# A change to a kernel

A Trainium2 kernel in raw Bass. Each change is traced through the code before it is run; then its result is given, and at the end why.

## The inputs

From the reference program:

~~~python
kernel_name = 'mk_vit_tower_d1_tok_img1024_r4_d382f7'
~~~

The reference program's inputs, by name, type and shape:

~~~text
x: float32 [16, 3, 96, 96]
L0_tok_W: float32 [256, 768]
L0_tok_b: float32 [256]
L0_attn_ln1_w: float32 [256]
L0_attn_ln1_b: float32 [256]
L0_attn_ln2_w: float32 [256]
L0_attn_ln2_b: float32 [256]
L0_attn_att_tmk: float32 [1, 1, 256]
L0_attn_att_tmv: float32 [1, 1, 256]
L0_attn_att_tmr: float32 [1, 1, 256]
L0_attn_time_decay: float32 [256]
L0_attn_time_first: float32 [256]
L0_attn_Wk: float32 [256, 256]
L0_attn_Wv: float32 [256, 256]
L0_attn_Wr: float32 [256, 256]
L0_attn_Wo: float32 [256, 256]
L0_attn_ffn_tmk: float32 [1, 1, 256]
L0_attn_ffn_tmr: float32 [1, 1, 256]
L0_attn_Wkey: float32 [1024, 256]
L0_attn_Wrec: float32 [256, 256]
L0_attn_Wval: float32 [256, 1024]
L0_ffn_w_gate: float32 [768, 256]
L0_ffn_w_up: float32 [768, 256]
L0_ffn_w_down: float32 [256, 768]
~~~

## The kernel

This version passes the check below. Parts that the changes do not touch are left out, as marked.

~~~python
import concourse.bass as bass
from concourse import mybir
from contextlib import ExitStack
P = 128
D = 256
FB = D // P
IMGS, TOK = 16, 36
NT = IMGS * TOK
PATCH = 3 * 16 * 16
PK = PATCH // P
WARM = 9
WARM1 = 12
WARM2 = 18
# ... lines 14 to 16 left out
CH = 2
CI = IMGS // CH
CT = NT // CH
TP = TOK + 1
HK = 1024 // P
FF = 768
FK = FF // P
# ... lines 24 to 30 left out
LN_EPS = 1e-5
# ... lines 32 to 40 left out
def build(nc, patches_d, vecs_d, wtok_d, wk_d, wv_d, wr_d, wo_d, wrec_d, wkey_d, wval_d, wgate_d, wup_d,
# ... lines 42 to 46 left out
    AX = mybir.AxisListType
    ctx = ExitStack()
    with ctx:
        def sb(name, *shape, dtype=fp32):
            return ctx.enter_context(nc.sbuf_tensor(name, list(shape), dtype))
        def sem(name):
            return ctx.enter_context(nc.semaphore(name))
        front = sb("front", P, PK * (NT + D))
        patches = front[:, 0:PK * NT].rearrange("p (c k t) -> p c k t", c=CH, k=PK)
        wtok = front[:, PK * NT:PK * (NT + D)].rearrange("p (k n) -> p k n", k=PK)
        hidden = front[:, 0:HK * NT].rearrange("p (k t) -> p k t", t=NT)
        vecs = sb("vecs", P, len(VECS), FB)
        wk, wv, wr, wo, wrec = (sb(n, P, FB, D) for n in ("wk", "wv", "wr", "wo", "wrec"))
        wkey = sb("wkey", P, FB, HK * P)
        wval = sb("wval", P, HK, D)
        ffn_raw = sb("ffn_raw", P, 3, FF * D // P)
        ffn_int = sb("ffn_int", P, FF * D // P, dtype=int16)
        ffn_hi = sb("ffn_hi", P, 3, FF * D // P, dtype=fp16)
        ffn_lo = sb("ffn_lo", P, 3, FF * D // P, dtype=fp16)
# ... lines 66 to 69 left out
        ident = sb("ident", P, P)
        mean_w = sb("mean_w", P, P)
        eps1 = sb("eps1", P, 1)
# ... lines 73 to 78 stand in the diff
        wrow = sb("wrow", P, 3, FK)
        wrinv = sb("wrinv", P, 3, FK)
        h = sb("h", P, CH, FB, CT)
        dev = sb("dev", P, CH, FB, CT)
        sq = sb("sq", P, CH, FB, CT)
        lnr = sb("lnr", P, CH, 2, CT)
        x0 = sb("x0", P, CH, FB, CT)
        hn = sb("hn", P, CH, FB * CI, TP)
        dm, xk, xv, xr, tmp = (sb(n, P, CH, FB, CT) for n in ("dm", "xk", "xv", "xr", "tmp"))
# ... lines 88 to 115 left out
        gate_f, sig_f = rows(xk), rows(xv)
        up_f, silu_f = ((rows(tmp)[:, 0, :], rows(tmp)[:, 1, :], rows(dm)[:, 0, :]),
                        (rows(xr)[:, 0, :], rows(xr)[:, 1, :], rows(dm)[:, 1, :]))
# ... lines 119 to 121 left out
        mx = sb("mx", P, 5, FK)
# ... lines 123 to 130 left out
        ps = ctx.enter_context(nc.psum_tensor("ps", [P, 8, 512], fp32))
        names = (["in_patch0_%d" % j for j in range(PIECES)] + ["in_wtok%d" % j for j in range(PIECES)]
                 + ["in_patch1"] + ["in_" + n for n in (
            "vecs", "wk", "wv", "wr", "wo", "wrec", "wkey", "wval", "ffn0", "ffn1", "ffn2")] + ["stored"])
# ... lines 135 to 140 stand in the diff
        wt_done, wt_hi_ready, wt_lo_ready = sem("wt_done"), sem("wt_hi_ready"), sem("wt_lo_ready")
        (tok_done, mean_done, var_done, k_done, v_done, r_done, o_done, rec_done, key_done, val_done) = (
            sem(n) for n in ("tok_done", "mean_done", "var_done", "k_done", "v_done", "r_done", "o_done",
                             "rec_done", "key_done", "val_done"))
        gate_done, up_done, down_done = sem("gate_done"), sem("up_done"), sem("down_done")
        h_ready, dev_ready, sq_ready, ln_ready, rstd_ready = (
            sem(n) for n in ("h_ready", "dev_ready", "sq_ready", "ln_ready", "rstd_ready"))
        h_dve_ready, dev_half_ready, sq_half_ready, fold_ready = (
            sem(n) for n in ("h_dve_ready", "dev_half_ready", "sq_half_ready", "fold_ready"))
        norm_ready, x0_ready, hn_ready, dm_ready, mix_ready = (
            sem(n) for n in ("norm_ready", "x0_ready", "hn_ready", "dm_ready", "mix_ready"))
        kp_ready, v_ready, abs_ready, ea_ready, soft_ready, logsig_ready, sig_r_ready = (
            sem(n) for n in ("kp_ready", "v_ready", "abs_ready", "ea_ready", "soft_ready", "logsig_ready",
                             "sig_r_ready"))
        pp_ready, first_ready, arg0_ready, arg1_ready, diff_ready, exp01_ready, gain_ready = (
            sem(n) for n in ("pp_ready", "first_ready", "arg0_ready", "arg1_ready", "diff_ready", "exp01_ready",
                             "gain_ready"))
        ev_ready, weight_ready, value_ready, den_ready, bonus_ready, num_ready = (
# ... lines 159 to 166 stand in the diff
                             "fac_ready", "scale_ready"))
        gate_f_ready, sig_f_ready, up_f_ready, silu_f_ready, silu_pool_ready, prod_pool_ready = (
            sem(n) for n in ("gate_f_ready", "sig_f_ready", "up_f_ready", "silu_f_ready", "silu_pool_ready",
                             "prod_pool_ready"))
        mxup_ready, mxsilu_ready = sem("mxup_ready"), sem("mxsilu_ready")
        xq_ready, xhi_ready, xlo_ready = sem("xq_ready"), sem("xhi_ready"), sem("xlo_ready")
        gate_ready, up_ready = sem("gate_ready"), sem("up_ready")
        gq_ready, sig_ready, sigq_ready, silu_ready = (
            sem(n) for n in ("gq_ready", "sig_ready", "sigq_ready", "silu_ready"))
        gq0_ready, uq_pool_ready, up_f5_ready, tq_pool_ready, tq0_ready, oq0_ready = (
            sem(n) for n in ("gq0_ready", "uq_pool_ready", "up_f5_ready", "tq_pool_ready", "tq0_ready",
                             "oq0_ready"))
        tq_ready, uq_ready, prod_ready, oq_ready, ohi_ready, olo_ready, out_sc_ready, out_ready = (
            sem(n) for n in ("tq_ready", "uq_ready", "prod_ready", "oq_ready", "ohi_ready", "olo_ready",
                             "out_sc_ready", "out_ready"))
        def cols(t, c):
            return t[:, c, :, :]
        def imgs(t, c, b=None):
            if b is None:
                return t[:, c, :, :].rearrange("p b (i t) -> p (b i) t", t=TOK)
            return t[:, c, b, :].rearrange("p (i t) -> p i t", t=TOK)
        def now(t, c, b=None):
            return t[:, c, :, 1:TP] if b is None else t[:, c, b * CI:(b + 1) * CI, 1:TP]
        def before(t, c, b=None):
# ... lines 191 to 193 left out
        def bank(n, count=1):
            return ps[:, n, 0:CT] if count == 1 else ps[:, n:n + count, 0:CT]
        def twice(ap):
            return ap.unsqueeze(1).to_broadcast([P, FB, CT])
# ... lines 198 to 206 stand in the diff
        block = ctx.enter_context(nc.Block())
        @block.sync
        def _(sp):
            for j in range(PIECES):
                s = slice(j * PK // PIECES, (j + 1) * PK // PIECES)
                sp.dma_start(wtok[:, s, :], wtok_d[:, s, :]).then_inc(dma["in_wtok%d" % j], 16)
                sp.dma_start(patches[:, 0, s, :], patches_d[:, 0, s, :]).then_inc(dma["in_patch0_%d" % j], 16)
            sp.dma_start(ffn_raw[:, 0, :], wgate_d).then_inc(dma["in_ffn0"], 16)
            sp.dma_start(patches[:, 1, :, :], patches_d[:, 1, :, :]).then_inc(dma["in_patch1"], 16)
            sp.dma_start(wk[:, :, :], wk_d).then_inc(dma["in_wk"], 16)
            sp.dma_start(wv[:, :, :], wv_d).then_inc(dma["in_wv"], 16)
            sp.dma_start(wr[:, :, :], wr_d).then_inc(dma["in_wr"], 16)
            sp.dma_start(wo[:, :, :], wo_d).then_inc(dma["in_wo"], 16)
            sp.dma_start(wrec[:, :, :], wrec_d).then_inc(dma["in_wrec"], 16)
            sp.dma_start(wkey[:, :, :], wkey_d).then_inc(dma["in_wkey"], 16)
            sp.dma_start(wval[:, :, :], wval_d).then_inc(dma["in_wval"], 16)
            for i, w in ((1, wup_d), (2, wdown_d)):
                sp.dma_start(ffn_raw[:, i, :], w).then_inc(dma["in_ffn%d" % i], 16)
            for c in range(CH):
                for m in range(FB):
                    sp.wait_ge(out_ready, FB * c + m + 1)
                    sp.dma_start(out_d[:, m, c * CT:(c + 1) * CT], x0[:, c, m, :])\
# ... lines 229 to 272 left out
        def _(act):
# ... lines 274 to 278 left out
            def embed(c, b):
                act.wait_ge(tok_done, FB * c + b + 1)
                act.activation(h[:, c, b, :], bank(TOKB[c] + b), ACT.Identity,
                               bias=tok_b[:, b:b + 1]).then_inc(h_ready, 1)
            def square(n, c):
                if (n, c) in HALVED:
                    act.wait_ge(dev_half_ready, HALVED.index((n, c)) + 1)
                    act.activation(sq[:, c, 0, :], dev[:, c, 0, :], ACT.Square).then_inc(sq_half_ready, 1)
                    act.wait_ge(dev_ready, CH * n + c + 1)
                    act.activation(sq[:, c, 1, :], dev[:, c, 1, :], ACT.Square).then_inc(sq_ready, 1)
                else:
                    act.wait_ge(dev_ready, CH * n + c + 1)
                    act.activation(cols(sq, c), cols(dev, c), ACT.Square).then_inc(sq_ready, 1)
            def rstd(n, c):
                act.wait_ge(var_done, CH * n + c + 1)
                t = lnr[:, c, 0, :]
                act.activation(t, bank(VAR[n][c]), ACT.Ln, bias=eps1[:, :]).then_inc(ln_ready, 1)
                if n == 0:
                    act.activation(lnr[:, c, 1, :], bank(VAR[n][c]), ACT.Ln, bias=eps2[:, :],
                                   scale=1.0 + LN_EPS).then_inc(ln_ready, 1)
                    t = lnr[:, c, :, :]
                    act.wait_ge(ln_ready, 2 * (c + 1))
                else:
                    act.wait_ge(ln_ready, 2 * CH + CH * (n - 1) + c + 1)
                act.activation(t, t, ACT.Exp, scale=-0.5).then_inc(rstd_ready, 1)
            def key_out(c):
                act.wait_ge(k_done, c + 1)
                act.activation(kp[:, c, :, 1:TP].rearrange("p (b i) t -> p b i t", b=FB),
                               bank(KB[c], 2).rearrange("p b (i t) -> p b i t", t=TOK), ACT.Copy).then_inc(kp_ready, 1)
# ... lines 308 to 316 stand in the diff
                act.activation(cols(ea, c), bank((RB, RECB)[n][c], 2), ACT.Abs).then_inc(abs_ready, 1)
            def soft_exp(n, c):
                act.wait_ge(abs_ready, CH * n + c + 1)
                act.activation(cols(ea, c), cols(ea, c), ACT.Exp, scale=-1.0).then_inc(ea_ready, 1)
            def soft_log(n, c):
                act.wait_ge(ea_ready, CH * n + c + 1)
                act.activation(cols(ea, c), cols(ea, c), ACT.Ln, bias=1.0).then_inc(soft_ready, 1)
            def sigmoid_out(n, c):
                act.wait_ge(logsig_ready, CH * n + c + 1)
                act.activation(cols(ea, c), cols(ea, c), ACT.Exp).then_inc(sig_r_ready, 1)
            def exps01(c):
                act.wait_ge(arg0_ready, FB * (c + 1))
                act.wait_ge(arg1_ready, c + 1)
                act.activation(now(ex01, c), now(ex01, c), ACT.Exp).then_inc(exp01_ready, 1)
            def gain_out(c):
                act.wait_ge(diff_ready, FB * (c + 1))
                act.activation(now(gain, c), now(gain, c), ACT.Exp).then_inc(gain_ready, 1)
            def quotient(c):
                act.wait_ge(den_ready, c + 1)
                act.activation(cols(den, c), cols(den, c), ACT.Ln).then_inc(lnden_ready, 1)
                act.wait_ge(lnden_ready, c + 1)
                act.activation(cols(den, c), cols(den, c), ACT.Exp, scale=-1.0).then_inc(quot_ready, 1)
            def weights_out(g0, g1):
                flat = ffn_hi[:, :, :].rearrange("p a b -> p (a b)")
                for g in range(g0, g1):
                    act.wait_ge(wt_done, g + 1)
                    act.activation(flat[:, g * 512:(g + 1) * 512], ps[:, WTB[g], :], ACT.Copy)\
                        .then_inc(wt_hi_ready, 1)
            def relu(c, m):
# ... lines 346 to 348 left out
                act.activation(hidden[:, m, c * CT:(c + 1) * CT], bank(KEYB[m % 2]), ACT.Relu)\
                    .then_inc(relu_ready, 1)
            def square_hidden(c, m):
                act.wait_ge(relu_ready, HK * c + m + 1)
                t = hidden[:, m, c * CT:(c + 1) * CT]
                act.activation(t, t, ACT.Square).then_inc(hid_ready, 1)
# ... lines 355 to 361 left out
            exps01(0)
            square(0, 1)
            soft_abs(0, 0)
# ... lines 365 to 376 stand in the diff
            gain_out(1)
            soft_exp(0, 1)
            soft_log(0, 1)
# ... lines 380 to 390 left out
                if m - 1 < ACT_SQ[0]:
                    square_hidden(0, m - 1)
            if ACT_SQ[0] == HK:
# ... lines 394 to 399 stand in the diff
            soft_exp(1, 1)
            for m in range(1, HK):
                relu(1, m)
# ... lines 403 to 410 left out
            rstd(2, 0)
            weights_out(0, 1)
            square(2, 1)
# ... lines 414 to 420 stand in the diff
                    act.activation(dst[:, m, c * CT:(c + 1) * CT], bank(TILEB[(CH * m + c) % 6]), ACT.Copy,
                                   scale=wrow[:, i, m:m + 1]).then_inc(ready, 1)
            def to_int(dst, src, i, m, ready):
                act.activation(dst[:, m, :], src[:, m, :], ACT.Copy, scale=fac[:, i:i + 1]).then_inc(ready, 1)
# ... lines 425 to 430 left out
            for m in range(FK):
# ... lines 432 to 435 left out
                act.activation(sig[:, m, :], gate_q[:, m, :], ACT.Sigmoid, scale=sc[:, 1:2])\
# ... lines 437 to 439 left out
            for j, m in enumerate(POOLED):
                act.wait_ge(gq_ready, m)
                act.activation(gate_f[:, j, :], gate_q[:, m, :], ACT.Copy).then_inc(gate_f_ready, 1)
# ... lines 443 to 451 left out
            for m in (3, 2, 4, 5):
                to_int(silu_q, sig, 3, m, tq_ready)
                if m in POOLED2:
                    act.wait_ge(tq_ready, (3, 2, 4, 5).index(m) + 1)
                    act.activation(silu_f[m - POOLED2[0]], silu_q[:, m, :], ACT.Copy).then_inc(silu_f_ready, 1)
# ... lines 457 to 461 left out
        def _(dve):
            def block_maxima(i):
                dve.wait_ge(dma["in_ffn%d" % i], 16)
                w3 = ffn_raw[:, i, :].rearrange("p (n q) -> p n q", q=QB)
                dve.tensor_reduce(bmax[:, i, :], w3, AX.X, ALU.max, apply_absolute_value=True)\
                    .then_inc(bmax_ready, 1)
            def block_scales(i):
                dve.wait_ge(bmax_ready, i + 1)
                dve.tensor_scalar(bmax[:, i, :], bmax[:, i, :], 1.0 / 7.0, TINY, ALU.mult, ALU.max)\
                    .then_inc(bscale_ready, 1)
                dve.wait_ge(bscale_ready, i + 1)
                dve.reciprocal(binv[:, i, :], bmax[:, i, :]).then_inc(binv_ready, 1)
# ... lines 474 to 479 stand in the diff
            def row_scales(i):
                blocks = FK if i < 2 else FB
                s3 = bmax[:, i, :].rearrange("p (m n) -> p m n", m=blocks)
                dve.wait_ge(bscale_ready, i + 1)
                dve.tensor_reduce(wrow[:, i, 0:blocks], s3, AX.X, ALU.max).then_inc(wrow_ready, 1)
# ... lines 485 to 487 left out
                dve.scalar_tensor_tensor(s3, s3, WTOP, wrinv[:, i, 0:blocks].unsqueeze(2)
                                         .to_broadcast([P, blocks, NQB // blocks]), ALU.mult, ALU.mult)\
                    .then_inc(brel_ready, 1)
                dve.tensor_scalar(wrow[:, i, 0:blocks], wrow[:, i, 0:blocks], 1.0 / WTOP, None, ALU.mult)\
                    .then_inc(wrow_ready, 1)
            def rescale(i):
# ... lines 494 to 497 left out
                dve.tensor_tensor(w3, q3, bmax[:, i, :].unsqueeze(2).to_broadcast([P, NQB, QB]),
                                  ALU.mult).then_inc(wq_ready, 1)
            def weights_low(g0, g1):
                flat, low = (t[:, :, :].rearrange("p a b -> p (a b)") for t in (ffn_hi, ffn_lo))
                for g in range(g0, g1):
                    s = slice(g * 512, (g + 1) * 512)
# ... lines 504 to 538 stand in the diff
                dve.wait_ge(rstd_ready, c + 1)
                dve.tensor_tensor(cols(x0, c), cols(dev, c), twice(lnr[:, c, 0, :]), ALU.mult)\
                    .then_inc(x0_ready, 1)
            def affine(n, c):
# ... lines 543 to 549 stand in the diff
                dve.tensor_tensor(imgs(dm, c), now(hn, c), before(hn, c), ALU.subtract).then_inc(dm_ready, 1)
# ... lines 551 to 556 stand in the diff
            def maxima(c):
                dve.wait_ge(kp_ready, c + 1)
                dve.tensor_tensor_scan(run(pp, c), wseg[:, :, :, :].rearrange("p b i t -> p (b i t)"), run(kp, c), NEG,
                                       ALU.add, ALU.max).then_inc(pp_ready, 1)
            def first_maxima(c):
                dve.wait_ge(pp_ready, c + 1)
                for b in range(FB):
                    s = slice(b * CI, (b + 1) * CI)
                    dve.tensor_scalar(pp[:, c, s, 0:1], kp[:, c, s, 1:2], floor[:, b:b + 1], None, ALU.add)\
                        .then_inc(first_ready, 1)
            def exponents(c):
                dve.wait_ge(first_ready, FB * (c + 1))
                for b in range(FB):
                    dve.scalar_tensor_tensor(now(ex[0], c, b), before(pp, c, b), wneg[:, b:b + 1],
                                             now(pp, c, b), ALU.add, ALU.subtract).then_inc(arg0_ready, 1)
                dve.tensor_tensor(now(ex[1], c), now(kp, c), now(pp, c), ALU.subtract).then_inc(arg1_ready, 1)
            def bonus_exponents(c):
                for b in range(FB):
                    dve.scalar_tensor_tensor(now(gain, c, b), now(kp, c, b), first[:, b:b + 1],
                                             before(pp, c, b), ALU.add, ALU.subtract).then_inc(diff_ready, 1)
# ... lines 577 to 593 left out
            def numerator(c):
                dve.wait_ge(gain_ready, c + 1)
                dve.wait_ge(v_ready, c + 1)
                dve.scalar_tensor_tensor(imgs(num, c), now(gain, c), GAIN_TOP, imgs(v, c), ALU.min, ALU.mult)\
# ... lines 598 to 600 left out
                dve.tensor_tensor(imgs(num, c), imgs(num, c), before(aa, c), ALU.add).then_inc(num_ready, 1)
            def logsig(n, c):
                dve.wait_ge(soft_ready, CH * n + c + 1)
                dve.scalar_tensor_tensor(cols(ea, c), bank((RB, RECB)[n][c], 2), 0.0, cols(ea, c), ALU.min,
                                         ALU.subtract).then_inc(logsig_ready, 1)
            def scaled(c):
                dve.wait_ge(num_ready, c + 1)
                dve.wait_ge(sig_r_ready, c + 1)
                dve.tensor_tensor(cols(num, c), cols(num, c), cols(ea, c), ALU.mult).then_inc(scaled_ready, 1)
            def rwkv(c):
                dve.wait_ge(quot_ready, c + 1)
                dve.wait_ge(scaled_ready, c + 1)
                dve.tensor_tensor(cols(xk, c), cols(num, c), cols(den, c), ALU.mult).then_inc(rw_ready, 1)
            def residual(c):
# ... lines 615 to 629 stand in the diff
                for b in range(FB):
                    dve.wait_ge(val_done, FB * c + b + 1)
                    dve.tensor_tensor(xv[:, c, b, :], ea[:, c, b, :], bank(VALB[c] + b), ALU.mult)\
# ... lines 633 to 638 stand in the diff
            dve.wait_ge(wneg_ready, 1)
            dve.tensor_scalar(wneg[:, :], wneg[:, :], -1.0, None, ALU.mult).then_inc(wneg_ready, 1)
# ... lines 641 to 643 left out
            for b in range(FB):
                dve.tensor_scalar(wseg[:, b, :, 1:TP], wseg[:, b, :, 1:TP], wneg[:, b:b + 1], None, ALU.add)\
                    .then_inc(wseg_ready, 1)
            dve.wait_ge(wseg_ready, 1 + FB)
            embed(0, 1)
# ... lines 649 to 655 stand in the diff
            mix(0, 0, 0)
            mix(0, 0, 1)
            mix(0, 0, 2)
            outer_norm(0)
            maxima(0)
            first_maxima(0)
# ... lines 662 to 667 stand in the diff
            value_state(0)
            normalise(0, 1)
# ... lines 670 to 676 left out
            scaled(0)
            rwkv(0)
# ... lines 679 to 685 stand in the diff
            normalise(1, 0)
            affine(1, 0)
# ... lines 688 to 696 left out
            scaled(1)
            rwkv(1)
# ... lines 699 to 709 stand in the diff
            affine(1, 1)
            shift(1, 1)
            mix(1, 1, 0)
# ... lines 713 to 719 stand in the diff
            deviation(2, 0)
            row_scales(1)
            rescale(1)
            fold_squares(2, 0)
            block_maxima(2)
            block_scales(2)
            round_weights(2)
# ... lines 727 to 744 stand in the diff
            def core_max(i):
                dve.wait_ge(mxb_done, i + 1)
                dve.tensor_reduce(top[:, i:i + 1], ps[:, MXB, 0:P], AX.X, ALU.max).then_inc(top_ready, 1)
# ... lines 748 to 752 left out
            def scale(i, one):
                dve.wait_ge(top_ready, i + 1)
                small(dve.tensor_scalar(isc[:, i:i + 1], top[:, i:i + 1], 1.0 / QMAX, TINY if one is None else one[1],
                                        ALU.mult, ALU.max))
                dve.reciprocal(fac[:, i:i + 1], isc[:, i:i + 1]).then_inc(fac_ready, 1)
                dve.tensor_scalar(sc[:, i:i + 1], isc[:, i:i + 1], 1.0 if one is None else one[0], None, ALU.mult)\
                    .then_inc(scale_ready, 1)
            def worth(i, a, b):
                small(dve.tensor_scalar(raw[:, i:i + 1], a, b, None, ALU.mult))
                small(dve.reciprocal(unit[:, i:i + 1], raw[:, i:i + 1]))
                small(dve.tensor_scalar(unit[:, i:i + 1], unit[:, i:i + 1], TINY, None, ALU.mult))
                return raw[:, i:i + 1], unit[:, i:i + 1]
            reduce_max(0, CH, mx_ready, CH)
# ... lines 766 to 795 left out
            for m in range(FK + 1):
# ... lines 797 to 808 left out
                if m:
# ... lines 810 to 813 left out
                    dve.tensor_reduce(mx[:, 3, m - 1:m], sig[:, m - 1, :], AX.X, ALU.max,
                                      apply_absolute_value=True).then_inc(mxsilu_ready, 1)
# ... lines 816 to 824 left out
            def product_max(m):
# ... lines 826 to 829 left out
                dve.tensor_reduce(mx[:, 4, m:m + 1], up[:, m, :], AX.X, ALU.max,
                                  apply_absolute_value=True).then_inc(mx_ready, 1)
# ... lines 832 to 849 left out
            reduce_max(4, FK, mx_ready, CH + 2 * FK)
            weights_low(6, 7)
            core_max(4)
            scale(4, by_prod)
            dve.wait_ge(fac_ready, 5)
            dve.tensor_scalar(prod_q[:, 0, :], up[:, 0, :], fac[:, 4:5], None, ALU.mult).then_inc(oq0_ready, 1)
            for m in range(FK):
# ... lines 857 to 862 left out
                dve.tensor_tensor(prod_lo[:, m, :], prod_q[:, m, :], prod_hi[:, m, :], ALU.subtract)\
                    .then_inc(olo_ready, 1)
                if m == 2:
                    dve.wait_ge(scale_ready, 5)
                    dve.tensor_scalar(out_sc[:, :], wrow[:, 2, 0:FB], sc[:, 4:5], None, ALU.mult)\
# ... lines 868 to 873 stand in the diff
                    dve.wait_ge(down_done, FB * c + m + 1)
                    dve.scalar_tensor_tensor(x0[:, c, m, :], bank(FB * c + m), out_sc[:, m:m + 1], h[:, c, m, :],
                                             ALU.mult, ALU.add).then_inc(out_ready, 1)
        @block.tensor
        def _(pe):
            def product(dst, w, src, m, c, blocks):
                for k in range(blocks):
                    last = pe.matmul(dst, w[:, k, m * P:(m + 1) * P], src[:, c, k, :], start=(k == 0), stop=(k == blocks - 1))
                return last
            def embed_first():
                for k in range(PK):
                    if k * PIECES % PK == 0:
                        pe.wait_ge(dma["in_wtok%d" % (k * PIECES // PK)], 16)
                        pe.wait_ge(dma["in_patch0_%d" % (k * PIECES // PK)], 16)
                    for m in range(FB):
                        last = pe.matmul(bank(TOKB[0] + m), wtok[:, k, m * P:(m + 1) * P], patches[:, 0, k, :],
                                         start=(k == 0), stop=(k == PK - 1))
                        if k == PK - 1:
                            last.then_inc(tok_done, 1)
            def embed(c, m, k0, k1):
                if (c, m, k0) == (1, 0, 0):
                    pe.wait_ge(dma["in_patch1"], 16)
                for k in range(k0, k1):
                    last = pe.matmul(bank(TOKB[c] + m), wtok[:, k, m * P:(m + 1) * P], patches[:, c, k, :],
                                     start=(k == 0), stop=(k == PK - 1))
                if k1 == PK:
                    last.then_inc(tok_done, 1)
            def spread(dst, src, c):
                for k in range(FB):
                    last = pe.matmul(dst, mean_w[:, :], src[:, c, k, :], start=(k == 0),
                                     stop=(k == FB - 1))
                return last
            def project(w, src, banks, done, c):
                for m in range(FB):
                    last = product(bank(banks[c] + m), w, src, m, c, FB)
                last.then_inc(done, 1)
            def key_head(c):
                if c == 0:
                    pe.wait_ge(dma["in_wk"], 16)
                    pe.wait_ge(h_ready, 1)
                    pe.wait_ge(h_dve_ready, 1)
                else:
                    pe.wait_ge(ln_ready, 2 * CH)
                pe.wait_ge(mix_ready, 3 * FB * c + FB)
                project(wk, xk, KB, k_done, c)
# ... lines 919 to 924 stand in the diff
                project(wv, xv, VB, v_done, c)
            def receptance_head(c, m):
                if c == 0:
                    pe.wait_ge(dma["in_wr"], 16)
                    pe.wait_ge(dev_ready, 1)
# ... lines 930 to 938 stand in the diff
                    pe.wait_ge(wq_ready, i + 1)
                    if g == 0:
# ... lines 941 to 945 left out
                    for j in range(4):
                        k, m = divmod(4 * (g % 3) + j, mb)
                        last = pe.transpose(ps[:, WTB[g], j * P:(j + 1) * P],
                                            ffn_raw[:, i, (m * kb + k) * P:(m * kb + k + 1) * P], ident[:, :])
# ... lines 950 to 956 stand in the diff
                pe.wait_ge(rw_ready, c + 1)
                for m in range(FB):
                    product(bank(OB[c] + m), wo, xk, m, c, FB).then_inc(o_done, 1)
# ... lines 960 to 965 stand in the diff
            def half_var(n, c):
                pe.wait_ge(sq_half_ready, HALVED.index((n, c)) + 1)
                half_mean(bank(VAR[n][c]), sq, c, 0)
                pe.wait_ge(sq_ready, CH * n + c + 1)
                half_mean(bank(VAR[n][c]), sq, c, 1).then_inc(var_done, 1)
            def mean1(c):
                pe.wait_ge(h_ready, FB * c + 1)
                if c == 0:
                    half_mean(bank(MEAN1[0]), h, 0, 0)
                    pe.wait_ge(h_dve_ready, 1)
                    half_mean(bank(MEAN1[0]), h, 0, 1).then_inc(mean_done, 1)
                else:
                    pe.wait_ge(ln_ready, 2)
                    spread(bank(MEAN1[c]), h, c).then_inc(mean_done, 1)
            def var1():
                pe.wait_ge(sq_ready, 2)
                spread(bank(VAR1[1]), sq, 1).then_inc(var_done, 1)
            pe.wait_ge(const_ready, 1)
            warm(WARM, 7)
# ... lines 985 to 987 left out
            half_var(0, 0)
# ... lines 989 to 991 left out
            mean1(1)
            value_head(0)
# ... lines 994 to 1021 stand in the diff
            def keys(c, m0, m1):
                if (c, m0) == (0, 0):
                    pe.wait_ge(dma["in_wkey"], 16)
                    pe.wait_ge(logsig_ready, CH)
                pe.wait_ge(mix_ready, 3 * FB * CH + 2 * FB * (c + 1))
                for m in range(m0, m1):
                    n = HK * c + m
                    if n >= 2:
                        pe.wait_ge(relu_ready, n - 1)
                    product(bank(KEYB[m % 2]), wkey, xk, m, c, FB).then_inc(key_done, 1)
# ... lines 1032 to 1038 stand in the diff
                for k in range(k0, k1):
                    if m == 0 and k < ACT_SQ[c]:
                        pe.wait_ge(hid_ready, sum(ACT_SQ[:c]) + k + 1)
                    elif m == 0:
                        pe.wait_ge(hid_dve_ready, HK * c - sum(ACT_SQ[:c]) + k - ACT_SQ[c] + 1)
                    last = pe.matmul(bank(VALB[c] + m), wval[:, k, m * P:(m + 1) * P],
                                     hidden[:, k, c * CT:(c + 1) * CT], start=(k == 0), stop=(k == HK - 1))
                if k1 == HK:
                    last.then_inc(val_done, 1)
            def mean3(b):
# ... lines 1049 to 1080 stand in the diff
            def spread_maxima(i):
                pe.wait_ge(mx1_ready, i + 1)
                if i == 0:
                    pe.wait_ge(dev_ready, 3 * CH)
# ... lines 1085 to 1093 left out
            def split_product(dst, w, hi, lo, ks, m, c, start, stop, lo_ready=None, count=0):
                ws = slice(m * P, (m + 1) * P)
                for k in ks:
                    pe.matmul(dst, w[0][:, k, ws], hi(k, c), start=start and k == ks[0], stop=False)
                    pe.matmul(dst, w[1][:, k, ws], hi(k, c), start=False, stop=False)
                if lo_ready is not None:
                    pe.wait_ge(lo_ready, count)
                for k in ks:
                    last = pe.matmul(dst, w[0][:, k, ws], lo(k, c), start=False, stop=stop and k == ks[-1])
# ... lines 1103 to 1137 left out
            def down(c, m, k):
                pe.wait_ge(ohi_ready, k + 1)
                pe.wait_ge(wt_lo_ready, 7 + 3 * k // FK)
                last = split_product(bank(FB * c + m), wdown, products(prod_hi), products(prod_lo), (k,), m, c, k == 0, k == FK - 1,
# ... lines 1142 to 1183 left out
~~~

## The check

Each version is built for the chip and then run in the instruction-level simulator with its race detector on. The run must end, and the outputs must be finite and agree with the reference within bounds. A version can fail by a data race, a semaphore race, a deadlock, NaN or inf, wrong values, a read of memory that it has not written, or a refusal by the build. The simulator fills memory that was never written with NaN and refuses most reads of bytes that still belong to an earlier tile. The race detector takes semaphore waits and drains, with what follows from them, as order. Queue order serves between TensorE's matmuls and transposes, except in the row-tile case below; on another engine it does not order a compute instruction's write after an earlier compute instruction's read, whatever the distance. It also counts as data races, when nothing orders them, two engines on one PSUM bank and 32-partition quadrant, reads included; two matmuls from different row tiles of one tiling mode into one bank and quadrant; and two Pool instructions in which different Q7 cores both read or both write the same 16 partitions, the cores being counted from each operand's start partition. A wait on an engine's compute instruction covers its earlier compute instructions. Most reads of SBUF or PSUM bytes last written under another tensor's name are refused, padding included.

## Change 1, to the kernel above

~~~diff
--- before.py
+++ after.py
@@ -73,6 +73,9 @@
         eps2 = sb("eps2", P, 1)
         wneg = sb("wneg", P, FB)
         floor = sb("floor", P, FB)
+        wo_sum = sb("wo_sum", P, FB)
+        wo_mean = sb("wo_mean", P, FB, P)
+        wo_shift = sb("wo_shift", P, FB)
         wseg = sb("wseg", P, FB, CI, TP)
         bmax = sb("bmax", P, 3, NQB)
         binv = sb("binv", P, 3, NQB)
@@ -135,6 +138,9 @@
         dma = {n: sem(n) for n in names}
         zeroed, const_ready, ident_ready = sem("zeroed"), sem("const_ready"), sem("ident_ready")
         wneg_ready, wseg_ready, floor_ready = sem("wneg_ready"), sem("wseg_ready"), sem("floor_ready")
+        wo_sum_ready, wo_shift_ready = sem("wo_sum_ready"), sem("wo_shift_ready")
+        wo_mean_ready, wo_ready = sem("wo_mean_ready"), sem("wo_ready")
+        omean_done, omean_ready, h3_ready = sem("omean_done"), sem("omean_ready"), sem("h3_ready")
         bmax_ready, bscale_ready, binv_ready = sem("bmax_ready"), sem("bscale_ready"), sem("binv_ready")
         wround_ready, wq_ready = sem("wround_ready"), sem("wq_ready")
         wrow_ready, wrinv_ready, brel_ready = sem("wrow_ready"), sem("wrinv_ready"), sem("brel_ready")
@@ -159,8 +165,8 @@
             sem(n) for n in ("ev_ready", "weight_ready", "value_ready", "den_ready", "bonus_ready", "num_ready"))
         lnden_ready, quot_ready, scaled_ready, rw_ready = (
             sem(n) for n in ("lnden_ready", "quot_ready", "scaled_ready", "rw_ready"))
-        x1_ready, hx_ready, relu_ready, hid_ready, hid_dve_ready = (
-            sem(n) for n in ("x1_ready", "hx_ready", "relu_ready", "hid_ready", "hid_dve_ready"))
+        hx_ready, relu_ready, hid_ready, hid_dve_ready = (
+            sem(n) for n in ("hx_ready", "relu_ready", "hid_ready", "hid_dve_ready"))
         gated_ready, h2_ready = sem("gated_ready"), sem("h2_ready")
         mx_ready, mx1_ready, mxb_done, top_ready, scale_step, fac_ready, scale_ready = (
             sem(n) for n in ("mx_ready", "mx1_ready", "mxb_done", "top_ready", "scale_step",
@@ -198,9 +204,10 @@
         TOKB, MEAN1, VAR1 = (0, 2), (4, 6), (6, 7)
         KB, VB, RB = (0, 6), (2, 0), (4, 2)
         WTB = (0, 1, 4, 5, 0, 1, 0, 5, 4)
-        OB, MEAN2, VAR2, RECB, KEYB, VALB = (4, 0), (6, 0), (7, 1), (4, 0), (2, 3), (6, 4)
+        OB, VAR2, RECB, KEYB, VALB = (4, 0), (7, 1), (4, 0), (2, 3), (6, 4)
         MEAN3, VAR3 = (6, 2), (7, 3)
-        MEAN, VAR = (MEAN1, MEAN2, MEAN3), (VAR1, VAR2, VAR3)
+        OMB = (6, 0)
+        MEAN, VAR = (MEAN1, None, MEAN3), (VAR1, VAR2, VAR3)
         HALVED = ((0, 0), (1, 0), (2, 1))
         TILEB = (2, 3, 4, 5, 0, 1)
         MXB = 6
@@ -308,9 +315,19 @@
             def value_out(c):
                 act.wait_ge(v_done, c + 1)
                 act.activation(cols(v, c), bank(VB[c], 2), ACT.Copy).then_inc(v_ready, 1)
+            def centre_out():
+                act.wait_ge(wo_shift_ready, 1)
+                for k in range(FB):
+                    act.activation(wo_mean[:, k, :], mean_w[:, :], ACT.Copy, scale=wo_sum[:, k:k + 1])\
+                        .then_inc(wo_mean_ready, 1)
+                    act.activation(wo[:, k, :], wo[:, k, :], ACT.Identity, bias=wo_shift[:, k:k + 1])\
+                        .then_inc(wo_ready, 1)
+            def out_mean(c):
+                act.wait_ge(omean_done, c + 1)
+                act.activation(lnr[:, c, 1, :], bank(OMB[c]), ACT.Copy).then_inc(omean_ready, 1)
             def soft_abs(n, c):
                 if n == 0:
-                    act.wait_ge(r_done, c + 1)
+                    act.wait_ge(r_done, FB * (c + 1))
                 else:
                     act.wait_ge(rec_done, c + 1)
                     act.wait_ge(scaled_ready, c + 1)
@@ -365,12 +382,14 @@
             gain_out(0)
             soft_exp(0, 0)
             rstd(0, 1)
+            centre_out()
             soft_log(0, 0)
             quotient(0)
             sigmoid_out(0, 0)
             key_out(1)
             value_out(1)
             square(1, 0)
+            out_mean(0)
             soft_abs(0, 1)
             rstd(1, 0)
             exps01(1)
@@ -394,6 +413,7 @@
                 square_hidden(0, HK - 1)
             square(1, 1)
             rstd(1, 1)
+            out_mean(1)
             sigmoid_out(1, 0)
             soft_abs(1, 1)
             relu(1, 0)
@@ -414,7 +434,9 @@
             weights_out(1, 3)
             rstd(2, 1)
             weights_out(3, 6)
-            act.preload_act_table_set("sigmoid_and_others")
+            def sigmoid_table():
+                act.preload_act_table_set("sigmoid_and_others")
+            sigmoid_table()
             def evacuate(dst, i, done, ready, m):
                 for c in range(CH):
                     act.wait_ge(done, CH * m + c + 1)
@@ -474,6 +496,8 @@
             def round_weights(i):
                 w3 = ffn_raw[:, i, :].rearrange("p (n q) -> p n q", q=QB)
                 q3 = ffn_int[:, :].rearrange("p (n q) -> p n q", q=QB)
+                if i:
+                    dve.wait_ge(wq_ready, i)
                 dve.wait_ge(binv_ready, i + 1)
                 dve.tensor_tensor(q3, w3, binv[:, i, :].unsqueeze(2).to_broadcast([P, NQB, QB]),
                                   ALU.mult).then_inc(wround_ready, 1)
@@ -504,35 +528,34 @@
                     dve.wait_ge(wt_hi_ready, g + 1)
                     dve.tensor_tensor(low[:, s], ps[:, WTB[g], :], flat[:, s], ALU.subtract)\
                         .then_inc(wt_lo_ready, 1)
+            def local_max(c):
+                dve.wait_ge(norm_ready, 2 * CH + c + 1)
+                dve.tensor_reduce(mx[:, 0, c:c + 1], cols(dev, c), AX.XY, ALU.max, apply_absolute_value=True)\
+                    .then_inc(mx_ready, 1)
             def embed(c, b):
                 dve.wait_ge(dma["in_vecs"], 16)
                 dve.wait_ge(tok_done, FB * c + b + 1)
                 dve.tensor_scalar(h[:, c, b, :], bank(TOKB[c] + b), tok_b[:, b:b + 1], None,
                                   ALU.add).then_inc(h_dve_ready, 1)
             def deviation(n, c):
-                src = x0 if n == 1 else h
-                dve.wait_ge(mean_done, CH * n + c + 1)
+                dve.wait_ge(mean_done, (0, None, CH)[n] + c + 1)
                 if (n, c) in HALVED:
-                    dve.tensor_tensor(dev[:, c, 0, :], src[:, c, 0, :], bank(MEAN[n][c]), ALU.subtract)\
+                    dve.tensor_tensor(dev[:, c, 0, :], h[:, c, 0, :], bank(MEAN[n][c]), ALU.subtract)\
                         .then_inc(dev_half_ready, 1)
-                    dve.tensor_tensor(dev[:, c, 1, :], src[:, c, 1, :], bank(MEAN[n][c]), ALU.subtract)\
+                    dve.tensor_tensor(dev[:, c, 1, :], h[:, c, 1, :], bank(MEAN[n][c]), ALU.subtract)\
                         .then_inc(dev_ready, 1)
                 else:
-                    dve.tensor_tensor(cols(dev, c), cols(src, c), twice(bank(MEAN[n][c])), ALU.subtract)\
+                    dve.tensor_tensor(cols(dev, c), cols(h, c), twice(bank(MEAN[n][c])), ALU.subtract)\
                         .then_inc(dev_ready, 1)
-            def fold_tokens(n, c):
-                src = x0 if n == 1 else h
-                if n == 1:
-                    dve.wait_ge(x1_ready, FB * (c + 1))
-                else:
-                    dve.wait_ge(h2_ready, FB * (c + 1))
-                dve.tensor_tensor(dev[:, c, 0, :], src[:, c, 0, :], src[:, c, 1, :], ALU.add).then_inc(fold_ready, 1)
+            def fold_tokens(c):
+                dve.wait_ge(h2_ready, FB * (c + 1))
+                dve.tensor_tensor(dev[:, c, 0, :], h[:, c, 0, :], h[:, c, 1, :], ALU.add).then_inc(fold_ready, 1)
             def fold_squares(n, c):
                 dve.wait_ge(sq_ready, CH * n + c + 1)
                 dve.tensor_tensor(sq[:, c, 0, :], sq[:, c, 0, :], sq[:, c, 1, :], ALU.add).then_inc(fold_ready, 1)
             def normalise(n, c):
                 dve.wait_ge(rstd_ready, CH * n + c + 1)
-                dst = tmp if n == 0 else dev
+                dst = (tmp, xv, dev)[n]
                 dve.tensor_tensor(cols(dst, c), cols(dev, c), twice(lnr[:, c, 1 if n == 0 else 0, :]), ALU.mult)\
                     .then_inc(norm_ready, 1)
             def outer_norm(c):
@@ -543,7 +566,7 @@
                 dve.wait_ge(norm_ready, CH * n + c + 1)
                 for b in range(FB):
                     w, o = ((ln1_w, ln1_b), (ln2_w, ln2_b))[n]
-                    dve.tensor_scalar(now(hn, c, b), imgs(tmp if n == 0 else dev, c, b), w[:, b:b + 1], o[:, b:b + 1],
+                    dve.tensor_scalar(now(hn, c, b), imgs(tmp if n == 0 else xv, c, b), w[:, b:b + 1], o[:, b:b + 1],
                                       ALU.mult, ALU.add).then_inc(hn_ready, 1)
             def shift(n, c):
                 dve.wait_ge(hn_ready, FB * (CH * n + c + 1))
@@ -551,6 +574,8 @@
             def mix(n, c, j):
                 dve.wait_ge(dm_ready, CH * n + c + 1)
                 dst, m = (((xk, tmk), (xv, tmv), (xr, tmr)) if n == 0 else ((xr, ftmr), (xk, ftmk)))[j]
+                if n == 1 and j == 1:
+                    dve.wait_ge(omean_done, c + 1)
                 for b in range(FB):
                     dve.scalar_tensor_tensor(imgs(dst, c, b), imgs(dm, c, b), m[:, b:b + 1],
                                              before(hn, c, b), ALU.mult, ALU.add).then_inc(mix_ready, 1)
@@ -615,15 +640,26 @@
                 dve.wait_ge(x0_ready, c + 1)
                 for b in range(FB):
                     dve.wait_ge(o_done, FB * c + b + 1)
-                    t = x0[:, c, b, :]
-                    dve.tensor_tensor(t, t, bank(OB[c] + b), ALU.add).then_inc(x1_ready, 1)
+                    last = dve.tensor_tensor(dev[:, c, b, :], x0[:, c, b, :], bank(OB[c] + b), ALU.add)
+                    if b == 0 and (1, c) in HALVED:
+                        last.then_inc(dev_half_ready, 1)
+                last.then_inc(dev_ready, 1)
             def square_relu(c, m):
                 dve.wait_ge(relu_ready, HK * c + m + 1)
                 t = hidden[:, m, c * CT:(c + 1) * CT]
                 dve.tensor_tensor(t, t, t, ALU.mult).then_inc(hid_dve_ready, 1)
             def hx(c):
-                dve.wait_ge(x1_ready, FB * (c + 1))
-                dve.tensor_tensor(cols(h, c), cols(h, c), cols(x0, c), ALU.add).then_inc(hx_ready, 1)
+                dve.wait_ge(dev_ready, CH + c + 1)
+                dve.tensor_tensor(cols(h, c), cols(h, c), cols(dev, c), ALU.add).then_inc(hx_ready, 1)
+            def out_centre():
+                dve.wait_ge(dma["in_wo"], 16)
+                dve.tensor_reduce(wo_sum[:, :], wo[:, :, :], AX.X, ALU.add).then_inc(wo_sum_ready, 1)
+                dve.wait_ge(wo_sum_ready, 1)
+                dve.tensor_scalar(wo_shift[:, :], wo_sum[:, :], -1.0 / D, None, ALU.mult).then_inc(wo_shift_ready, 1)
+            def add_mean(c):
+                dve.wait_ge(h2_ready, FB * (c + 1))
+                dve.wait_ge(omean_ready, c + 1)
+                dve.tensor_tensor(cols(h, c), cols(h, c), twice(lnr[:, c, 1, :]), ALU.add).then_inc(h3_ready, 1)
             def channel_out(c):
                 dve.wait_ge(sig_r_ready, CH + c + 1)
                 dve.wait_ge(hx_ready, c + 1)
@@ -633,6 +669,7 @@
                         .then_inc(gated_ready, 1)
                     dve.wait_ge(gated_ready, FB * c + b + 1)
                     dve.tensor_tensor(h[:, c, b, :], h[:, c, b, :], xv[:, c, b, :], ALU.add).then_inc(h2_ready, 1)
+            dve.wait_ge(const_ready, 9)
             dve.wait_ge(dma["in_vecs"], 16)
             dve.tensor_scalar(floor[:, :], first, 0.0, None, ALU.min).then_inc(floor_ready, 1)
             dve.wait_ge(floor_ready, 1)
@@ -649,7 +686,6 @@
             deviation(0, 0)
             block_maxima(0)
             block_scales(0)
-            dve.wait_ge(const_ready, 9)
             normalise(0, 0)
             affine(0, 0)
             shift(0, 0)
@@ -662,6 +698,7 @@
             deviation(0, 1)
             exponents(0)
             bonus_exponents(0)
+            out_centre()
             row_scales(0)
             arrival(0)
             weight_state(0)
@@ -679,7 +716,6 @@
             mix(0, 1, 2)
             maxima(1)
             residual(0)
-            deviation(1, 0)
             first_maxima(1)
             exponents(1)
             bonus_exponents(1)
@@ -699,11 +735,9 @@
             outer_norm(1)
             hx(0)
             residual(1)
-            fold_tokens(1, 1)
             round_weights(0)
-            deviation(1, 1)
+            fold_squares(1, 1)
             hx(1)
-            fold_squares(1, 1)
             rescale(0)
             logsig(1, 0)
             normalise(1, 1)
@@ -713,7 +747,7 @@
             mix(1, 1, 1)
             block_maxima(1)
             channel_out(0)
-            fold_tokens(2, 0)
+            fold_tokens(0)
             block_scales(1)
             round_weights(1)
             logsig(1, 1)
@@ -727,18 +761,14 @@
             for m in range(ACT_SQ[1], HK):
                 square_relu(1, m)
             normalise(2, 0)
-            dve.wait_ge(norm_ready, 2 * CH + 1)
-            dve.tensor_reduce(mx[:, 0, 0:1], cols(dev, 0), AX.XY, ALU.max, apply_absolute_value=True)\
-                .then_inc(mx_ready, 1)
+            local_max(0)
             row_scales(2)
             rescale(2)
             channel_out(1)
             deviation(2, 1)
             weights_low(0, 3)
             normalise(2, 1)
-            dve.wait_ge(norm_ready, 2 * CH + 2)
-            dve.tensor_reduce(mx[:, 0, 1:2], cols(dev, 1), AX.XY, ALU.max, apply_absolute_value=True)\
-                .then_inc(mx_ready, 1)
+            local_max(1)
             def reduce_max(i, count, ready, seen):
                 dve.wait_ge(ready, seen)
                 dve.tensor_reduce(mx1[:, i:i + 1], mx[:, i, 0:count], AX.X, ALU.max).then_inc(mx1_ready, 1)
@@ -868,6 +898,9 @@
                         .then_inc(out_sc_ready, 1)
                 if m in (1, 3):
                     weights_low(7 + m // 2, 8 + m // 2)
+            for c in range(CH):
+                add_mean(c)
+            dve.wait_ge(h3_ready, CH)
             dve.wait_ge(out_sc_ready, 1)
             for c in range(CH):
                 for m in range(FB):
@@ -919,6 +952,7 @@
             def value_head(c):
                 if c == 0:
                     pe.wait_ge(dma["in_wv"], 16)
+                    pe.wait_ge(h_ready, 1 + FB)
                 else:
                     pe.wait_ge(kp_ready, 1)
                 pe.wait_ge(mix_ready, 3 * FB * c + 2 * FB)
@@ -930,9 +964,7 @@
                 else:
                     pe.wait_ge(v_ready, 1)
                 pe.wait_ge(mix_ready, 3 * FB * (c + 1))
-                last = product(bank(RB[c] + m), wr, xr, m, c, FB)
-                if m == FB - 1:
-                    last.then_inc(r_done, 1)
+                product(bank(RB[c] + m), wr, xr, m, c, FB).then_inc(r_done, 1)
             def weights(g0, g1):
                 for g in range(g0, g1):
                     i = g // 3
@@ -950,7 +982,7 @@
                     last.then_inc(wt_done, 1)
             def wkv_out(c):
                 if c == 0:
-                    pe.wait_ge(dma["in_wo"], 16)
+                    pe.wait_ge(wo_ready, FB)
                     pe.wait_ge(logsig_ready, 1)
                 else:
                     pe.wait_ge(v_ready, CH)
@@ -960,6 +992,11 @@
             def warm(count, b):
                 for _ in range(count):
                     pe.matmul(ps[:, b, 0:P], mean_w[:, :], mean_w[:, :], start=True, stop=True)
+            def warm_heads():
+                warm(WARM1, 6)
+            def warm_mix():
+                pe.wait_ge(v_ready, CH)
+                warm(WARM2, 1)
             def half_mean(dst, src, c, b):
                 return pe.matmul(dst, mean_w[:, :], src[:, c, b, :], start=(b == 0),
                                  stop=(b == FB - 1))
@@ -994,28 +1031,35 @@
             receptance_head(0, 0)
             receptance_head(0, 1)
             var1()
-            warm(WARM1, 6)
+            warm_heads()
             key_head(1)
             value_head(1)
             wkv_out(0)
             def spread_fold(dst, src, c, count):
                 pe.wait_ge(fold_ready, count)
                 return pe.matmul(dst, mean_w[:, :], src[:, c, 0, :], start=True, stop=True)
-            def mean2(c):
+            def out_means(c):
                 if c == 0:
+                    pe.wait_ge(wo_mean_ready, FB)
+                    pe.wait_ge(ln_ready, 2 * CH)
                     pe.wait_ge(kp_ready, CH)
-                    for b in range(FB):
-                        pe.wait_ge(x1_ready, b + 1)
-                        last = half_mean(bank(MEAN2[0]), x0, 0, b)
-                    last.then_inc(mean_done, 1)
-                else:
-                    pe.wait_ge(x1_ready, FB * CH)
-                    spread_fold(bank(MEAN2[c]), dev, c, 1).then_inc(mean_done, 1)
+                else:
+                    pe.wait_ge(dev_ready, CH + 2)
+                for k in range(FB):
+                    last = pe.matmul(bank(OMB[c]), wo_mean[:, k, :], xk[:, c, k, :],
+                                     start=(k == 0), stop=(k == FB - 1))
+                last.then_inc(omean_done, 1)
+            def var2():
+                spread_fold(bank(VAR2[1]), sq, 1, 1).then_inc(var_done, 1)
+            def mean3_fold():
+                spread_fold(bank(MEAN3[0]), dev, 0, 2).then_inc(mean_done, 1)
+            def var3_fold():
+                spread_fold(bank(VAR3[0]), sq, 0, 3).then_inc(var_done, 1)
             def receptance(c):
                 if c == 0:
                     pe.wait_ge(dma["in_wrec"], 16)
                 else:
-                    pe.wait_ge(dev_ready, CH + 2)
+                    pe.wait_ge(omean_ready, CH)
                     pe.wait_ge(ln_ready, 3 * CH)
                 pe.wait_ge(mix_ready, 3 * FB * CH + 2 * FB * c + FB)
                 project(wrec, xr, RECB, rec_done, c)
@@ -1032,7 +1076,7 @@
             def values(c, m, k0=0, k1=HK):
                 if c == 0:
                     pe.wait_ge(dma["in_wval"], 16)
-                    pe.wait_ge(dev_ready, CH + 1)
+                    pe.wait_ge(omean_ready, 1)
                     pe.wait_ge(ln_ready, 2 * CH + 1)
                 else:
                     pe.wait_ge(logsig_ready, CH + 1)
@@ -1049,32 +1093,33 @@
                 pe.wait_ge(h2_ready, FB + b + 1)
                 if b == 0:
                     pe.wait_ge(relu_ready, HK * CH)
-                return half_mean(bank(MEAN3[1]), h, 1, b)
-            mean2(0)
+                last = half_mean(bank(MEAN3[1]), h, 1, b)
+                if b == FB - 1:
+                    last.then_inc(mean_done, 1)
+            out_means(0)
             receptance_head(1, 0)
+            half_var(1, 0)
             receptance_head(1, 1)
-            half_var(1, 0)
-            pe.wait_ge(v_ready, CH)
-            warm(WARM2, 1)
+            warm_mix()
             receptance(0)
             keys(0, 0, 5)
             wkv_out(1)
             keys(0, 5, HK)
-            mean2(1)
+            out_means(1)
             values(0, 0, 0, 4)
-            spread_fold(bank(VAR2[1]), sq, 1, 2).then_inc(var_done, 1)
+            var2()
             values(0, 0, 4, HK)
             values(0, 1)
             receptance(1)
             keys(1, 0, 4)
-            spread_fold(bank(MEAN3[0]), dev, 0, 3).then_inc(mean_done, 1)
+            mean3_fold()
             keys(1, 4, HK)
-            spread_fold(bank(VAR3[0]), sq, 0, 4).then_inc(var_done, 1)
+            var3_fold()
             values(1, 0)
             values(1, 1)
             mean3(0)
             weights(0, 1)
-            mean3(1).then_inc(mean_done, 1)
+            mean3(1)
             weights(1, 3)
             half_var(2, 1)
             weights(3, 6)
~~~

### Trace

1. Hunks in order.
 - New SBUF `wo_sum`, `wo_mean` (2×128 fp32 = 1024 B), `wo_shift`. Seven semaphores are added and `x1_ready` goes.
 - `OMB = (6, 0)` takes the place of `MEAN2`; `MEAN[1]` is None.
 - ACT: `centre_out` rewrites `wo` and fills `wo_mean`; `out_mean` copies bank `OMB[c]` to `lnr[:, c, 1, :]`; `soft_abs` waits `r_done` at FB*(c+1). `sigmoid_table` only wraps the preload.
 - DVE: `round_weights` waits `wq_ready`; `local_max` wraps old code; `deviation` loses n=1; `fold_tokens` keeps only h; `normalise(1)` writes `xv`; `affine` reads it; `mix(1,c,1)` waits `omean_done`; `residual` writes `dev`; `hx` adds `dev`; `out_centre` and `add_mean` are new; `const_ready` 9 is waited first.
 - PE: `value_head` gains a wait; `r_done` counts per m; `wkv_out` waits `wo_ready`; `out_means` replaces `mean2`; `half_var(1, 0)` moves between the receptance heads; other calls are wrapped; fold counts drop by one.

2. Is the arithmetic the same? `wo_sum[p,k]` is the sum of `wo[p,k,:]` over 256 columns, and `wo` gets bias -sum/256, so each row is centred. `x0` is `dev` times a per-token factor, with `dev` = h minus its mean, so `x0` has zero mean. Hence `x0 + wo'·xk` is x1 minus its mean, which is what `deviation(1, c)` used to give. `wo_mean` = `mean_w`·`wo_sum` gives the dropped mean, provided `mean_w` holds 1/256, as the two-block sum in `spread` requires. `hx` adds the centred value; norm 3 subtracts its own mean, so it is unmoved by the missing shift; `add_mean` restores it before the last `h[:, c, m, :]` is read. The values agree up to rounding.

3. Are the first reads of the new tensors ordered? `out_centre` waits `in_wo` 16, reduces, waits `wo_sum_ready`, then increments `wo_shift_ready`. `centre_out` waits that, so its reads of `wo_sum`, `wo_shift` and the DMA's `wo` follow. The in-place write of `wo` also follows the reduce that read it. `mean_w` comes from constants; DVE's opening `const_ready` wait of 9 precedes `wo_shift_ready`. PE waits `wo_ready` 2 before `wkv_out(0)` and `wo_mean_ready` 2 before `out_means(0)`. Copy with a `[P,1]` scale and Identity with a `[P,1]` bias are forms that the Trainium skill's ScalarE page allows.

4. Counts. `dev_ready`: deviation(0,0)=1, (0,1)=2, residual(0)=3, residual(1)=4, deviation(2,0)=5, (2,1)=6. `square(1, c)` waits 3 and 4; `spread_maxima` waits 6. `dev_half_ready` goes 1, 2, 3 as `HALVED` indexes it. `mean_done`: 1, 2, then `mean3_fold` 3 and `mean3(1)` 4; deviation(2,c) waits CH+c+1 = 3, 4. `fold_ready`: squares(1,1)=1, tokens(0)=2, squares(2,0)=3, matching 1, 2, 3. `var_done` keeps its order 1 to 6. `r_done` reaches 2 and 4. All agree, and each semaphore is raised by one engine.

5. PSUM bank 6. `out_means(0)` writes it after `KB[1]` = 6, 7; the read by `key_out(1)` is covered by `kp_ready` CH. Earlier readers, deviation(0,1) and `rstd(0,0)`, precede `key_head(1)`, and `ln_ready` 4 is waited too. The next writer, `values(0)`, waits `omean_ready` 1, which covers ACT's read. The write of bank 7 by `half_var(1, 0)` also follows `kp_ready` 2.

6. PSUM banks 0 and 1. `wkv_out(1)` writes 0, 1 and `residual(1)` reads them. `out_means(1)` writes 0 after `dev_ready` CH+2 = 4, the end of `residual(1)`. `var2` in bank 1 comes later on PE. `receptance(1)` writes 0, 1 after `omean_ready` 2 and `ln_ready` 6, so both ACT reads are over.

7. Removed `x1_ready` waits: who now holds `receptance(0)` off banks 4, 5, which `residual(0)` reads from `OB[0]`? `half_var(1, 0)` precedes it on PE and waits `sq_ready` 3, which follows `dev_ready` 3. That order holds through ACT.

8. Does `residual` overwrite `dev` early? The readers of the first `dev` are square (through `sq_ready`, `var_done`, `rstd_ready`), `normalise(0,c)` (`norm_ready`, waited in `affine`) and `outer_norm` (`x0_ready`, waited in `residual`). After the new write, `dev` must live until `hx`. `fold_tokens(0)` rewrites it after `h2_ready`, and `channel_out` waits `hx_ready`; deviation(2,1) lies behind `channel_out(1)` likewise, with `mean3` reading its h2. `normalise(1)` no longer destroys it.

9. `xv` as target of `normalise(1,c)`: PE's `value_head(1)` read it, and `rstd_ready` follows a `var_done` later on PE. `channel_out` rewrites `xv` after `affine`, whose reads are fenced by `hn_ready` in `shift`. Other views of `xv`, if any, in lines 88 to 115 are not shown.

10. `xk`: `mix(1,c,1)` overwrites what `wkv_out(c)` and `out_means(c)` read. The wait on `omean_done` c+1 covers both, as PE issues `wkv_out` first and a wait covers earlier instructions.

11. `lnr[:, c, 1, :]`: its old reader `normalise(0,c)` precedes `mix_ready`, on which PE's path to `omean_done` rests. `rstd` for n≥1 writes only index 0, so the saved mean survives to `add_mean`. There h's earlier readers are closed: deviation(2) by the chain through `rstd_ready`, PE's `mean3` by `mean_done`. `h3_ready` 2 then fences the final read.

12. Deadlock. ACT `centre_out` stands after `rstd(0, 1)`; DVE reaches `out_centre` after `bonus_exponents(0)`, needing `kp_ready` 1 and `mean_done` 2, among others, from before. ACT `out_mean(0)` needs `out_means(0)`: `kp_ready` 2 was given by `key_out(1)` before, `rw_ready` 1 by `rwkv(0)`, whose `sigmoid_out(0, 0)` is also earlier on ACT. PE's `half_var(1, 0)` needs `square(1, 0)`, which precedes `out_mean(0)` on ACT and needs `residual(0)`, whose `o_done` precedes both on PE. `receptance_head(1, 1)` then frees `soft_abs(0, 1)`. ACT `out_mean(1)` follows `rstd(1, 1)`, whose `var2` is after `out_means(1)` on PE. DVE's `fold_squares(1, 1)` needs `square(1, 1)`, needing `residual(1)` just above. No cycle appears.

13. The `const_ready` 9 at DVE's head would hang only if a constant depended on DVE; its producers lie in left-out lines. `wq_ready` in `round_weights(1)`, `(2)` is met by `rescale(0)`, `(1)`, which stand earlier. The `h_ready` 3 in `value_head(0)` was already waited in `mean1(1)`.

14. SBUF grows by about 1 KiB and semaphores by six; the totals cannot be formed from what is printed.

15. No fault is found. The riskiest new access is the write of bank 0 by `out_means(1)` behind DVE's read in `residual(1)`; `pe.wait_ge(dev_ready, CH + 2)` closes it. What doubt remains lies in left-out aliases and the constants' producers. The forecast is a pass.

Verdict before the run: it passes the check (chance of passing: 87 in 100).

### Result

The version passed the check.

## Why change 1 passed

A near version failed with a data race:

~~~text
PsumBankConflict: PSUM bank conflict (core 0): Activation READ(ps) and the earlier PE WRITE(ps) both use PSUM bank 6, partitions 0-31, and nothing orders them: the earlier instruction is PE instruction #79 and engine Activation is only synchronized with PE instructions through #69.
Prior Instruction I-1045 :  PE Matmult out=[dt.float32@ps_set+3072:[[4096, 128], [1, 288]]] in=[dt.float32@xk_set+288:[[1152, 128], [1, 288]], dt.float32@wo_mean_set+128:[[256, 128], [1, 128]]] start_tensor_calc=False stop_tensor_calc=True tile_size=(128, 128) tile_position=(0, 0)  update:S[omean_done]++1
[cut]
~~~

From that version to this one:

~~~diff
--- before.py
+++ after.py
@@ -328,5 +328,5 @@
             def soft_abs(n, c):
                 if n == 0:
-                    act.wait_ge(r_done, c + 1)
+                    act.wait_ge(r_done, FB * (c + 1))
                 else:
                     act.wait_ge(rec_done, c + 1)
@@ -497,4 +497,6 @@
                 w3 = ffn_raw[:, i, :].rearrange("p (n q) -> p n q", q=QB)
                 q3 = ffn_int[:, :].rearrange("p (n q) -> p n q", q=QB)
+                if i:
+                    dve.wait_ge(wq_ready, i)
                 dve.wait_ge(binv_ready, i + 1)
                 dve.tensor_tensor(q3, w3, binv[:, i, :].unsqueeze(2).to_broadcast([P, NQB, QB]),
@@ -951,4 +953,5 @@
                 if c == 0:
                     pe.wait_ge(dma["in_wv"], 16)
+                    pe.wait_ge(h_ready, 1 + FB)
                 else:
                     pe.wait_ge(kp_ready, 1)
@@ -962,7 +965,5 @@
                     pe.wait_ge(v_ready, 1)
                 pe.wait_ge(mix_ready, 3 * FB * (c + 1))
-                last = product(bank(RB[c] + m), wr, xr, m, c, FB)
-                if m == FB - 1:
-                    last.then_inc(r_done, 1)
+                product(bank(RB[c] + m), wr, xr, m, c, FB).then_inc(r_done, 1)
             def weights(g0, g1):
                 for g in range(g0, g1):
@@ -1042,4 +1043,5 @@
                     pe.wait_ge(wo_mean_ready, FB)
                     pe.wait_ge(ln_ready, 2 * CH)
+                    pe.wait_ge(kp_ready, CH)
                 else:
                     pe.wait_ge(dev_ready, CH + 2)
~~~

`out_means(0)` writes bank `OMB[0]` = 6, one of the two banks (6 and 7) that `key_head(1)` fills and `key_out(1)` reads on ACT through `bank(KB[c], 2)`. Nothing earlier on PE waits for that read. `value_head(1)` waits `kp_ready` only to 1. `wkv_out(0)` needs `rw_ready` 1, which rests on `sigmoid_out(0, 0)`, and that stands before `key_out(1)` on ACT. `ln_ready` 4 is older still. Only `pe.wait_ge(kp_ready, CH)`, with CH = 2, puts the write after the read. The replaced `mean2(0)` began with the same wait, which protected bank 6 before the change.

The near version lacks that line. Its message names the PE write at `ps_set+3072`, which is 6 × 512, so bank 6. It reads `xk_set+288` and `wo_mean_set+128`, the k = 1 matmul of `out_means(0)`. The Activation instruction is not named; it is likely `key_out(1)`, because `out_mean(0)` waits on `omean_done`.

The rule is in the check and the message, and the Trainium skill's PSUM page agrees: two engines on one bank and 32-partition quadrant must be ordered, reads included. How the near version behaves on a chip was not run.

The trace in hindsight. The forecast was right. Step 5 decided it: it puts the bank 6 write behind `key_out(1)` by `kp_ready` CH, the wait whose absence failed the near version. Step 15 names bank 0 in `out_means(1)` as the riskiest write, and its closing by `dev_ready` 4 also holds. No step's conclusion proves false. Step 8 stops one reader short: `normalise(1, 1)` reads `dev` after `hx(1)`, but `affine(1, 1)` waits for its `norm_ready` before `deviation(2, 1)` writes there again. Steps 9, 13 and 14 left open other views of `xv`, the producers behind `const_ready` 9, and the space total, all resting on left-out lines; the pass settles these for the simulator and the build.

To carry over. When a new matmul takes over the PSUM bank and queue place of a removed one, list every engine that still reads the bank's previous contents and check that the removed block's wait for the last such read is carried over.
